# A change to a kernel

A Trainium2 kernel in raw Bass. Each change is traced through the code before it is run; then its result is given, and at the end why.

## The inputs

The reference program's inputs, by name, type and shape:

~~~text
L0_attn_x: float32 [8, 512, 128]
L0_attn_w_in: float32 [128, 128]
L0_attn_log_lambda: float32 [128]
L0_attn_w_out: float32 [128, 128]
L0_attn_D_skip: float32 [128]
L0_attn_ln1_g: float32 [128]
L0_attn_ln1_b: float32 [128]
L0_attn_ln2_g: float32 [128]
L0_attn_ln2_b: float32 [128]
L0_attn_w1: float32 [256, 128]
L0_attn_b1: float32 [256]
L0_attn_w2: float32 [128, 256]
L0_attn_b2: float32 [128]
L0_ffn_router_w: float32 [8, 128]
L0_ffn_w1: float32 [8, 256, 128]
L0_ffn_w2: float32 [8, 128, 256]
L1_attn_Wq: float32 [128, 128]
L1_attn_Wk: float32 [128, 128]
L1_attn_Wv: float32 [128, 128]
L1_attn_Wo: float32 [128, 128]
L1_ffn_gate_w: float32 [128, 8]
L1_ffn_bias: float32 [8]
L1_ffn_up_w: float32 [8, 128, 512]
L1_ffn_up_b: float32 [8, 512]
L1_ffn_down_w: float32 [8, 512, 128]
L1_ffn_down_b: float32 [8, 128]
L1_ffn_sw_up: float32 [128, 512]
L1_ffn_sb_up: float32 [512]
L1_ffn_sw_down: float32 [512, 128]
L1_ffn_sb_down: float32 [128]
~~~

## The kernel

This version passes the check below. Parts that the changes do not touch are left out, as marked.

~~~python
import concourse.bass as bass
from concourse import mybir
from contextlib import ExitStack
F32 = mybir.dt.float32
F32R = mybir.dt.float32r
BF16 = mybir.dt.bfloat16
I32 = mybir.dt.int32
ALU = mybir.AluOpType
ACT = mybir.ActivationFunctionType
AX = mybir.AxisListType
P = 128
B, T = 8, 512
TB = T // P
NT = B * TB
E = 8
F0 = 2
F1 = 4
H, DH = 16, 8
HG = 4
# ... lines 20 to 24 left out
SLOTS = sum(GS)
BODIES = SLOTS // (2 * TB)
RINGB = 4
G = H // HG
SLAB = P // HG
EPS = 1e-5
ZR = 8
NEG = -1e30
BIG = 3e38
LOW = -50.0
VEC = ['L0_attn_log_lambda', 'L0_attn_D_skip', 'L0_attn_ln1_g', 'L0_attn_ln1_b', 'L0_attn_ln2_g',
# ... lines 36 to 41 stand in the diff
    eng.wait_ge(sem, count)
    if not isinstance(count, int):
        eng.sem_inc(wait_apart.pace[eng.engine])
def setup(nc, s, A, sem, sb):
    nat = sb("nat", [P, 10, P])
    vrow = sb("vrow", [NVEC, P])
    uprow = sb("uprow", [E * F1, P])
    rtrow = sb("rtrow", [E, P])
    brow = sb("brow", [1, 2 * P + E])
    sel = sb("sel", [1, 3, P])
    one = sb("one", [1, P])
    stats = sb("stats", [P, NT, 6])
# ... lines 54 to 91 stand in the diff
            pool.memset(s.ident[:, :], 0.0).then_inc(cst, 1)
            pool.memset(s.identb[:, :], 0.0).then_inc(cst, 1)
            pool.memset(s.later[:, :], 0.0).then_inc(cst, 1)
            pool.memset(s.laterT[:, :], 0.0).then_inc(cst, 1)
            pool.memset(s.before[:, :], 1.0).then_inc(cst, 1)
            pool.memset(s.zero[:, :], 0.0).then_inc(cst, 1)
            pool.memset(s.keep[:, :], 1.0).then_inc(cst, 1)
            pool.wait_ge(cst, 7)
            pool.affine_select(out=s.before[:, :], in_=s.before[:, :], compare_op=ALU.is_gt, fill=0.0, base=0,
                               pattern=[[1, P]], channel_multiplier=-1).then_inc(cst, 1)
            for g in range(NG):
                pool.memset(s.keep[:, E * TB * FIRST[g]:E * TB * (FIRST[g] + GROUPS[g]):TB * GROUPS[g]], 0.0).then_inc(cst, 1)
            pool.memset(s.keep[:, E * NT:E * NT + 1], 0.0).then_inc(cst, 1)
            pool.memset(s.onesb[:, :], 1.0).then_inc(cst, 1)
            pool.iota(s.tileno[:, :], pattern=[[1, max(GS)]], base=0, channel_multiplier=0, allow_small_or_imprecise_dtypes=True).then_inc(cst, 1)
            for m in (s.ident, s.identb):
# ... lines 108 to 114 left out
                pool.memset(s.rev[:, e:e + 1], float(E - e)).then_inc(cst, 1)
            pool.memset(s.eps1[:, :], EPS).then_inc(cst, 1)
            pool.memset(s.eps2[:, :], EPS * EPS).then_inc(cst, 1)
            pool.memset(s.low[:, :], LOW).then_inc(cst, 1)
            pool.memset(one[:, :], 1.0).then_inc(cst, 1)
            pool.memset(sel[:, :, :], 0.0).then_inc(cst, 1)
            pool.wait_ge(cst, CONSTANTS)
            selv = sel[:, :, :].rearrange("p r (g c) -> p r g c", g=HG)
            pool.memset(selv[:, 0, :, DH:2 * DH], -1.0).then_inc(cst2, 1)
            pool.memset(selv[:, 1, :, 2 * DH:3 * DH], -1.0).then_inc(cst2, 1)
            pool.memset(selv[:, 1, :, 3 * DH:3 * DH + 2], 1.0).then_inc(cst2, 1)
# ... lines 126 to 150 stand in the diff
                ins.then_inc(chain, 1)
# ... lines 152 to 176 stand in the diff
            pe.transpose(at(4, 0, NVEC), vrow[:, :], s.ident[0:NVEC, 0:NVEC]).then_inc(turned, 1)
            pe.transpose(at(5, 0, E * F1), uprow[:, :], s.ident[0:E * F1, 0:E * F1]).then_inc(turned, 1)
            pe.transpose(at(6, 0, E), rtrow[:, :], s.ident[0:E, 0:E]).then_inc(turned, 1)
            for a, b in ((0, P), (2 * P, 2 * P + E)):
                pe.matmul(at(7, a, b), one[:, :], brow[:, a:b], start=True, stop=True)
            pe.matmul(at(7, P, 2 * P), one[:, :], one[:, :], start=True, stop=True).then_inc(turned, 1)
            for r in range(3):
# ... lines 184 to 193 stand in the diff
    for j in range(TB):
        m = dve.bn_stats(s.st[:, j, :], s.X[:, bass.ds(TB * b + j, 1), :])
    m.then_inc(st_ready, 1)
    wait_apart(dve, st_ready, b + (B * k + 1))
    if isinstance(b, int):
        for j in range(TB):
            m = dve.bn_aggr(s.mv[:, TB * b + j, :], s.st[:, j, :])
        m.then_inc(mv_ready, 2)
        return
    for j in range(TB):
        m = dve.bn_aggr(s.mvt[:, j, :], s.st[:, j, :])
    m.then_inc(mv_ready, 1)
    dve.wait_ge(mv_ready, 2 * b + (2 * B * k + 1))
    dve.tensor_copy(s.mv[:, bass.ds(TB * b, TB), :], s.mvt[:, :, :]).then_inc(mv_ready, 1)
STDS = (0, 2, 2, 4)
EARLY = TB * 3
def scale_roots(act, s, k):
    st_ready, mv_ready, std_ready, done = s.stats_sems
    tiles = slice(0, EARLY if k == 2 else NT)
    act.wait_ge(mv_ready, 2 * B * k + 2 * (EARLY // TB if k == 2 else B))
    act.activation(s.std[:, tiles], s.mv[:, tiles, 1], ACT.Sqrt, bias=s.eps1[:, :]).then_inc(std_ready, 1)
    if k == 0:
        act.activation(s.std2[:, :], s.mv[:, :, 1], ACT.Sqrt, bias=s.eps2[:, :], scale=1.0 + EPS).then_inc(std_ready, 1)
def scales(dve, s, k):
    st_ready, mv_ready, std_ready, done = s.stats_sems
    tiles = slice(0, EARLY if k == 2 else NT)
    dve.wait_ge(std_ready, STDS[k] + 1)
    dve.reciprocal(s.rstd[:, tiles], s.std[:, tiles]).then_inc(done, 1)
    if k == 0:
        dve.wait_ge(std_ready, 2)
        dve.reciprocal(s.rr[:, :], s.std2[:, :]).then_inc(done, 1)
    dve.wait_ge(done, STDS[k] + 1 + (k == 0))
# ... lines 226 to 236 left out
def top_of(dve, s, link, g, k, layer=0):
# ... lines 238 to 243 left out
    link(dve.tensor_reduce(top, L, AX.X, ALU.max))
    link(dve.tensor_tensor(hot, L, bc(top), ALU.is_equal))
    link(dve.tensor_tensor(hot, hot, rev, ALU.mult))
    link(dve.tensor_reduce(gt, hot, AX.X, ALU.max))
# ... lines 248 to 253 left out
def rank(pe, s, g, ps, layer=0):
# ... lines 255 to 257 left out
    pe.matmul(ps[:, 0:n], s.before[:, :], Mb, start=True, stop=True)
    pe.matmul(ps[:, n:2 * n], s.onesb[:, :], Mb, start=True, stop=True).then_inc(s.rank_ps, 1)
def read_rank(dve, s, g, ps, layer=0):
    dve.wait_ge(s.rank_ps, NG * layer + g + 1)
    n = E * TB * GROUPS[g]
    dve.tensor_copy(s.rk[:, 0:2 * n], ps[:, 0:2 * n]).then_inc(s.rank_read, 1)
def place(dve, s, link, g, layer=0):
# ... lines 265 to 269 left out
    before, inside = s.rk[:, 0:n], s.rk[:, n:2 * n]
# ... lines 271 to 278 left out
    link(dve.tensor_tensor_scan(ends, s.keep[:, E * NT:E * NT + E], tot, 0.0, ALU.mult, ALU.add))
# ... lines 280 to 287 left out
    link(dve.tensor_reduce(s.tef[0:1, slots], cmp, AX.X, ALU.add))
    link(dve.tensor_scalar(s.te[0:1, slots], s.tef[0:1, slots], float(E - 1), None, ALU.min))
    for k in range(2):
        hot, gt = s.hot[:, k, tiles, :], s.gt[:, tiles]
        link(dve.tensor_tensor(hot, hot, pos, ALU.mult))
        link(dve.tensor_reduce(gt, hot, AX.X, ALU.add))
# ... lines 294 to 305 left out
def lru_block(nc, s, A, sem, sb):
    def pair(name, shape):
        return [sb(f"{name}{k}", shape) for k in range(2)]
# ... lines 309 to 313 left out
    zeros, zeros_ready = spare[:, (2 * F0 + 2) * T:(2 * F0 + 2) * T + ZR * P], sem("zeros_ready")
    st2, mv2, sd2 = pair("st2", [P, TB, 6]), pair("mv2", [P, TB, 2]), pair("sd2", [P, TB])
    nm1, nmx = sb("nm1", [P, NT]), sb("nmx", [P, NT])
# ... lines 317 to 320 left out
    q = {n: sem(n + "_l") for n in names}
    bank = lambda k: s.ps[:, 512 * k:512 * k + 512]
    psT, psU, psX, psO = ([bank(2 * n), bank(2 * n + 1)] for n in range(4))
# ... lines 324 to 327 left out
    jobs = []
    for half, W in enumerate((s.w1T[:, :, :].rearrange("p e (c d) -> p (e c) d", c=F0), s.w2T[:, :, :])):
        for c in range(0, E * F0, 4):
            jobs.append(([s.stage[:, E * F0 * half + c + k, :] for k in range(4)],
                         W[:, c:c + 4, :].rearrange("p c d -> p (c d)")))
    job_bank = (psX[B % 2], psT[B % 2])
    with nc.Block() as block:
        @block.sync
        def _(sp):
            sp.wait_ge(zeros_ready, 1)
            for g, x in enumerate(s.xslots):
                sp.dma_start(x.rearrange("(p a n) d -> p a (n d)", a=GS[g] // ZR, n=ZR),
                             zeros.unsqueeze(1).broadcast_to([P, GS[g] // ZR, ZR * P])).then_inc(s.zeroed, 16)
            sp.dma_start(s.stage[:, 0:2 * E, :], A['L0_ffn_w1'].rearrange("e (c p) d -> p (e c) d", p=P)).then_inc(s.w0_in, 16)
            sp.dma_start(s.stage[:, 2 * E:4 * E, :].rearrange("p (e c) f -> p e (c f)", e=E),
                         A['L0_ffn_w2'].rearrange("e p f -> p e f")).then_inc(s.w0_in, 16)
            sp.dma_start(s.up[:, :, :], A['L1_ffn_up_w'].rearrange("e p f -> p e f")).then_inc(s.w1_in, 16)
            sp.dma_start(s.down[:, :, :], A['L1_ffn_down_w'].rearrange("e (c p) d -> p (e c) d", p=P)).then_inc(s.w1_in, 16)
            sp.wait_ge(s.zeroed, 16 * NG)
        @block.vector
        def _(dve):
# ... lines 349 to 359 left out
            def second_stats(b):
                k = b % 2
                dve.wait_ge(q["x1_ready"], b + 1)
                for j in range(TB):
                    w = dve.bn_stats(st2[k][:, j, :], x1[k][:, j, :])
                link(w)
                for j in range(TB):
                    w = dve.bn_aggr(mv2[k][:, j, :], st2[k][:, j, :])
# ... lines 368 to 376 left out
            def finish(b):
                dve.wait_ge(q["xb_ready"], b + 1)
                dve.wait_ge(q["mlp_ready"], b + 1)
                dve.tensor_tensor(s.X[:, tiles(b), :].rearrange("p j d -> p (j d)"), psO[b % 2], flat(xb[b % 2]), ALU.add)\
                   .then_inc(q["x_done"], 1)
            def third_scale(b):
                dve.wait_ge(q["sdx_ready"], b + 1)
                link(dve.reciprocal(s.rstd[:, tiles(b)], s.std[:, tiles(b)]))
                dve.scalar_tensor_tensor(nmx[:, tiles(b)], s.mv[:, tiles(b), 0], -1.0, s.rstd[:, tiles(b)], ALU.mult, ALU.mult)\
# ... lines 386 to 390 left out
            def turned(g):
                dve.wait_ge(q["w_turned"], g + 1)
                dve.tensor_copy(jobs[g][1], job_bank[1]).then_inc(q["w_odd"], 1)
            def turn(t):
# ... lines 395 to 409 left out
                if t == B:
                    turned(1)
                if t == B + 1:
                    turned(7)
                if before:
                    finish(t - 1)
                if t == B:
                    turned(3)
                    turned(5)
                if t + 1 < B:
                    recurrence(t + 1)
                if t == RANK - 1:
                    logits(t - 2)
                    dve.wait_ge(q["logit_read"], t - 1)
                    top_of(dve, s, link, 0, 0)
# ... lines 425 to 431 stand in the diff
                turn(t)
            logits(B - 1)
            s.linked = link.count
        @block.gpsimd
        def _(pool):
            def norm(b):
                if b >= 2:
                    pool.wait_ge(q["x1_ready"], b - 1)
                for j in range(TB):
                    t = TB * b + j
                    w = pool.tensor_scalar(u0[b % 2][:, j, :], s.X[:, t, :], s.mv[:, t, 0:1], s.rstd[:, t:t + 1],
                                           ALU.subtract, ALU.mult)
                w.then_inc(q["u0_ready"], 1)
            def outer(b):
# ... lines 446 to 451 left out
                pool.tensor_tensor(xb[k][:, :, :], xb[k][:, :, :], s.X[:, tiles(b), :], ALU.add).then_inc(q["xb_ready"], 1)
            pool.memset(zeros, 0.0).then_inc(zeros_ready, 1)
            pool.wait_ge(s.stats_sems[3], 2)
# ... lines 455 to 468 left out
        def _(act):
            def first_norm(b):
                for j in range(TB):
                    t = TB * b + j
                    w = act.activation(n1[b % 2][:, j, :], s.X[:, t, :], ACT.Identity, bias=nm1[:, t:t + 1], scale=s.rr[:, t:t + 1])
                w.then_inc(q["n1_ready"], 1)
            def input_(b):
                act.wait_ge(q["u_turned"], b + 1)
                act.activation(u1[b % 2][:, :], psT[b % 2], ACT.Identity, bias=s.vec[:, B1V:B1V + 1],
                               scale=s.vec[:, G1:G1 + 1]).then_inc(q["u1_ready"], 1)
            def turned_in(g):
                act.wait_ge(q["w_turned"], g + 1)
                act.copy(jobs[g][1], job_bank[0]).then_inc(q["w_even"], 1)
            def turn(t):
                here, before, third = t < B, 1 <= t <= B, t >= 2
                if before:
                    k = (t - 1) % 2
                    act.wait_ge(q["h_turned"], t)
                    act.activation(h[k][:, :], psT[k], ACT.Identity, bias=s.vec[:, B2V:B2V + 1],
                                   scale=s.vec[:, G2:G2 + 1]).then_inc(q["h_ready"], 1)
                if third:
                    b = t - 2
                    act.wait_ge(s.stats_sems[1], 2 * B + 2 * b + 2)
                    act.activation(s.std[:, tiles(b)], s.mv[:, tiles(b), 1], ACT.Sqrt, bias=s.eps1[:, :]).then_inc(q["sdx_ready"], 1)
                if before:
                    k = (t - 1) % 2
                    for c, ps in enumerate((psU[k], psX[k])):
                        act.wait_ge(q["hid_ready"], F0 * (t - 1) + c + 1)
                        w = act.activation(hm[k][:, c, :], ps, ACT.Relu, bias=s.vec[:, HB + c:HB + c + 1])
                    w.then_inc(q["hm_ready"], 1)
                if t == B:
                    turned_in(0)
# ... lines 501 to 506 left out
                if t == B + 1:
                    turned_in(6)
                if third:
                    act.wait_ge(q["nmx_ready"], b + 1)
                    for j in range(TB * b, TB * b + TB):
                        w = act.activation(s.XN[:, j, :], s.X[:, j, :], ACT.Identity, bias=nmx[:, j:j + 1], scale=s.rstd[:, j:j + 1])
                    w.then_inc(q["xn_ready"], 1)
                if t == B:
                    turned_in(2)
                if third:
                    act.wait_ge(q["xn_turned"], b + 1)
                    act.activation(s.xs[t % 2][:, :], psU[t % 2], ACT.Identity).then_inc(q["xs_ready"], 1)
                if t == B:
# ... lines 520 to 526 stand in the diff
            first_norm(1)
            for t in range(TURNS):
                turn(t)
        @block.tensor
        def _(pe):
            def turn_rows(source, ps, done):
                for j in range(TB):
                    w = pe.transpose(ps[:, j * P:j * P + P], source[:, j, :], s.ident[:, :])
                w.then_inc(done, 1)
            def weight_rows(g):
                if g >= 2:
                    pe.wait_ge(q["w_odd" if g % 2 else "w_even"], g // 2)
                for k, source in enumerate(jobs[g][0]):
                    w = pe.transpose(job_bank[g % 2][:, k * P:k * P + P], source, s.ident[:, :])
                w.then_inc(q["w_turned"], 1)
            def project(b):
                pe.wait_ge(q["u1_ready"], b + 1)
                pe.matmul(psU[b % 2], s.winT[:, :], u1[b % 2][:, :], start=True, stop=True).then_inc(q["up_ready"], 1)
            def turn(t):
# ... lines 546 to 554 left out
                if before:
# ... lines 556 to 558 left out
                    for c, ps in enumerate((psU[k], psX[k])):
                        pe.matmul(ps, s.m1T[:, P + c * P:2 * P + c * P], h[k][:, :], start=True, stop=True).then_inc(q["hid_ready"], 1)
# ... lines 561 to 611 left out
def normalise(dve, s, nb, mu, r, i, chain, count):
    tiles = bass.ds(TB * i, TB)
    dve.tensor_copy(mu[:, :], s.mv[:, tiles, 0])
    dve.tensor_copy(r[:, :], s.rstd[:, tiles])
    dve.tensor_copy(nb[:, :, :], s.X[:, tiles, :]).then_inc(chain, 1)
# ... lines 617 to 621 left out
def route(nc, s, sem):
    tag = "_route"
    nb_ready, turned, xs_ready, xn_ready, logit_ready, logit_read, xf_done, chain = (
        sem(n + tag) for n in ("nb_ready", "turned", "xs_ready", "xn_ready", "logit_ready", "logit_read", "xf_done", "chain"))
# ... lines 626 to 628 left out
    psT = [s.ps[:, 512 * k:512 * k + 512] for k in two]
    psL = [s.ps[:, 512 * (2 + k):512 * (2 + k) + TB * E].rearrange("p (j e) -> p j e", e=E) for k in two]
    psR = [s.ps[:, 512 * (4 + g):512 * (4 + g) + 512] for g in range(NG)]
    with nc.Block() as block:
        @block.vector
        def _(dve):
            def norm(b, k):
                dve.wait_ge(turned, b + 1)
# ... lines 637 to 642 left out
            scales(dve, s, 3)
# ... lines 644 to 653 left out
            wide = [P, NT, E]
# ... lines 655 to 671 left out
            link(dve.tensor_tensor(s.top[:, :, :], s.top[:, :, :], s.gt[:, :].unsqueeze(1).broadcast_to([P, 2, NT]), ALU.mult))
# ... lines 673 to 679 left out
        def _(act):
            act.sem_inc(xn_ready, 2)
            scale_roots(act, s, 3)
            with act.Fori(0, B // 2) as i:
                for k in two:
# ... lines 685 to 687 left out
                    act.wait_ge(turned, b + 3)
# ... lines 689 to 704 left out
        def _(pe):
            def turn(b, k):
                pe.wait_ge(nb_ready, b + 1)
                for j in range(TB):
                    m = pe.transpose(psT[k][:, j * P:j * P + P], nb[k][:, j, :], s.ident[:, :])
                m.then_inc(turned, 1)
            def logits(b, k):
                pe.wait_ge(xs_ready, b + 1)
                pe.wait_ge(logit_read, b + 1)
                for j in range(TB):
                    m = pe.matmul(psL[k][:, j, :], xs[k][:, j * P:j * P + P], s.gateW[:, :], start=True, stop=True)
                m.then_inc(logit_ready, 1)
            pe.sem_inc(turned, 2)
# ... lines 718 to 728 left out
class Sums:
    def __init__(self, sem, layer):
        self.gathered = [sem(f"gathered{w}_{layer}") for w in range(RINGB)]
        self.combined, self.chain, self.links, self.layer = sem(f"combined_{layer}"), sem(f"chain_sums_{layer}"), 0, layer
# ... lines 733 to 743 left out
def combine(dve, s, sums, b, x_done=None):
# ... lines 745 to 753 left out
    xs = s.X[:, TB * b:TB * b + TB, :]
# ... lines 755 to 757 left out
    if sums.layer == 1:
        link(dve.tensor_tensor(acc, acc, s.SH[:, TB * b:TB * b + TB, :], ALU.add))
        link(dve.tensor_reduce(s.mu[0][:, :], acc, AX.X, ALU.max, apply_absolute_value=True))
# ... lines 761 to 769 left out
def experts(nc, s, sem, layer, out=None):
    tag = "x" + str(layer)
    def sems(name, count):
        return [sem(f"{name}{k}{tag}") for k in range(count)]
# ... lines 774 to 780 left out
    sums = s.sums = Sums(sem, layer)
    x_load, loaded, w_ready = s.x_load, 16 * BODIES * layer, sem("w_ready" + tag)
    (x_turned, xT_ready, hid_ready, gelu_done, y_ready, yb_ready) = (
        sem(n + tag) for n in ("x_turned", "xT_ready", "hid_ready", "gelu_done", "y_ready", "yb_ready"))
    x_done = None
    if layer == 1:
        gb_ready, gT_ps, gT_ready, sh_ready, sg_done, sy_ready, sy_read, x_done, x_out = (
            sem(n + tag) for n in ("gb_ready", "gT_ps", "gT_ready", "sh_ready", "sg_done", "sy_ready", "sy_read", "x_done", "x_out"))
    NC = F0 if layer == 0 else F1
    bank = lambda k: s.ps[:, 512 * k:512 * k + 512]
    psT, psY, psH = [bank(0), bank(1)], [bank(2), bank(3)], [bank(4 + k) for k in range(RING)]
    psG, psS = s.ps[0:E + 1, 512 * 6:512 * 7], bank(7)
# ... lines 793 to 805 left out
    with nc.Block() as block:
        @block.sync
        def _(sp):
            def loads(g, n):
# ... lines 810 to 818 left out
            for g in range(NG):
                sp.wait_ge(scattered[g], 16 * 2 * TB * GROUPS[g] * (layer + 1))
                loads(g, 0)
                if g > 0:
                    stores(g - 1, GB[g - 1] - 1)
                with sp.Fori(0, GB[g] - 1) as n:
                    loads(g, n + 1)
                    stores(g, n)
            stores(NG - 1, GB[NG - 1] - 1)
            if layer == 1:
                for b in range(B):
                    sp.wait_ge(x_done, b + 1)
                    sp.dma_start(out[b].rearrange("(j p) d -> p j d", p=P), s.X[:, TB * b:TB * b + TB, :]).then_inc(x_out, 16)
# ... lines 832 to 844 left out
        def _(act):
            act.sem_inc(gelu_done, RING)
            def shared(b):
                for c in range(NC):
# ... lines 849 to 851 left out
                    act.activation(s.hs[b % 2][:, c, :], psH[c % 2], ACT.Gelu, bias=s.vec[:, SBU + c:SBU + c + 1]).then_inc(sg_done, 1)
# ... lines 853 to 881 left out
        def _(dve):
# ... lines 883 to 890 left out
            def turned(i, r):
# ... lines 892 to 959 left out
        def _(pe):
# ... lines 961 to 970 left out
            def shared_first(b, c):
                pe.wait_ge(sg_done, NC * b + (c + 1))
                pe.matmul(psH[c % 2], s.swup[:, c * P:c * P + P], s.xf[:, T * b:T * b + T], start=True, stop=True).then_inc(sh_ready, 1)
# ... lines 974 to 1047 left out
def attention(nc, s, sem, sb):
# ... lines 1049 to 1052 left out
    q = {n: sem(n + "_t") for n in names}
    qk_in = [sem(f"qk_in{g}") for g in range(G)]
    kept = [sem(f"kept{k}") for k in range(2)]
# ... lines 1056 to 1065 left out
    st_ready, mv_ready, std_ready, done = s.stats_sems
    nb, xs = s.nb[0], s.xs[0]
    bank = lambda k: s.ps[:, 512 * k:512 * k + 512]
# ... lines 1069 to 1072 left out
    NU, TWO_TILES = len(units), 3
# ... lines 1074 to 1077 left out
    with nc.Block() as block:
# ... lines 1079 to 1108 left out
        def _(pool):
            def norm_in(b, used):
                wait_apart(pool, q["turned"], used)
                tiles = bass.ds(TB * b, TB)
                pool.tensor_copy(s.mu[0][:, :], s.mv[:, tiles, 0]).then_inc(q["ln_in"], 1)
                pool.tensor_copy(s.r[0][:, :], s.rstd[:, tiles]).then_inc(q["ln_in"], 1)
                pool.tensor_copy(nb[:, :, :], s.X[:, tiles, :]).then_inc(q["ln_in"], 1)
# ... lines 1116 to 1176 left out
        def _(dve):
# ... lines 1178 to 1180 left out
            dve.tensor_copy(KZ[:, :, :].rearrange("p h (t c) -> p (h t) c", c=P),
                            s.zero[:, :].unsqueeze(1).broadcast_to([P, H * TB, P])).then_inc(q["slabs"], 1)
            dve.wait_ge(q["slabs"], 2)
            for g in range(HG):
                rows = slab(g)
                dve.tensor_scalar(KZ[rows, g:H:HG, :].rearrange("p h (t c) -> p h t c", c=P),
                                  s.zero[rows, :].unsqueeze(1).unsqueeze(1).broadcast_to([SLAB, G, TB, P]), s.sgn[rows, 2:3], None, ALU.add)\
                   .then_inc(q["slabs"], 1)
            dve.tensor_copy(identr[:, :], s.ident[:, :])
            dve.tensor_copy(Mc[:, :, :], s.zero[:, :].unsqueeze(1).broadcast_to([P, TB, P])).then_inc(q["slabs"], 1)
            scales(dve, s, 2)
            normalise(dve, s, nb, s.mu[1], s.r[1], 0, q["ln_in"], 1).then_inc(q["nb_ready"], 1)
            dve.wait_ge(q["slabs"], 7)
            def lower(b, k, ps):
                dve.wait_ge(q["high_ready"], 2 * b + (k + 1))
                dve.scalar_tensor_tensor(low[k][:, :], high[k][:, :].bitcast(F32), -1.0, ps, ALU.mult, ALU.add)\
                   .then_inc(q["p_ready"], 1)
            def maxima(n, gg, u):
                dve.wait_ge(q["s_ready"], NU * n + (u + 1))
                odd = (NU * gg + u) % 2
                ps = s.ps[:, 1024 * odd:1024 * odd + 1024]
                top = m[:, HG * gg:HG * gg + HG, :]
                if u == TWO_TILES:
                    tops = top[:, :, 0:3:2].rearrange("p g t -> p t g")
                    w = dve.tensor_reduce(tops, ps.rearrange("p (t g k) -> p t g k", t=2, g=HG), AX.X, ALU.max)
                else:
                    w = dve.tensor_reduce(top[:, :, (TB + 1, 3, TB, None, 1)[u]],
                                          ps.rearrange("p (t g k) -> p g t k", t=2, g=HG), AX.XY, ALU.max)
                w.then_inc(q["s_read"], 1)
            def negate(n, gg):
# ... lines 1211 to 1216 left out
                hi, lo = rows[:, :, :, 3 * DH], rows[:, :, :, 3 * DH + 1]
# ... lines 1218 to 1223 left out
            def divide(pair, half):
                dve.wait_ge(q["ot_ps"], pair + 1)
                v = MISC.rearrange("p (t l c) -> p t l c", l=2, c=2 * DH)
                dve.reciprocal(s.rd[:, :, :], v[:, :, :, DH]).then_inc(q["rd_ready"], 1)
                dve.wait_ge(q["rd_ready"], pair + 1)
                dst = AT[:, :, :].rearrange("p t (g a l d) -> p (t g) a l d", g=HG, a=2, l=2)[:, :, half, :, :]
                dve.tensor_tensor(dst, v[:, :, :, 0:DH], s.rd[:, :, :].unsqueeze(3).broadcast_to([P, TB * HG, 2, DH]), ALU.mult)\
                   .then_inc(q["a_ready"], 1)
            def finish(b):
                dve.wait_ge(q["wo_ps"], b + 1)
                out = s.X[:, bass.ds(TB * b, TB), :]
# ... lines 1235 to 1238 left out
            def body(b, first, last):
                more = not last
                for gg in range(G):
# ... lines 1242 to 1265 left out
                    elif gg == 0 and not first:
# ... lines 1267 to 1270 left out
                    elif gg == 3:
                        next_stats(b - 1)
                if first:
                    dve.wait_ge(std_ready, STDS[3])
                    dve.reciprocal(s.rstd[:, EARLY:NT], s.std[:, EARLY:NT]).then_inc(done, 1)
# ... lines 1276 to 1292 left out
        def _(act):
            act.sem_inc(q["e_ready"], 2)
            scale_roots(act, s, 2)
            def to_xs(b):
                act.wait_ge(q["turned"], b + 1)
                act.activation(xs[:, :], MISC, ACT.Identity).then_inc(q["xs_ready"], 1)
            def upper(b, k, ps):
# ... lines 1300 to 1302 left out
                act.activation(high[k][:, :], ps, ACT.Identity).then_inc(q["high_ready"], 1)
# ... lines 1304 to 1306 left out
            def exps(n, gg, first, end):
                for c in range(first, end):
# ... lines 1309 to 1311 left out
                    act.activation(Pb[:, NCH * (gg % 2) + c, :], bank(4 + c % 2), ACT.Exp, bias=s.low[:, :], scale=DH ** -0.5)\
# ... lines 1313 to 1346 left out
            act.activation(s.std[:, EARLY:NT], s.mv[:, EARLY:NT, 1], ACT.Sqrt, bias=s.eps1[:, :]).then_inc(std_ready, 1)
# ... lines 1348 to 1356 left out
        def _(pe):
            def turn_in(b):
                pe.wait_ge(q["nb_ready"], b + 1)
                for j in range(TB):
                    w = pe.transpose(MISC[:, j * P:j * P + P], nb[:, j, :], s.ident[:, :])
                w.then_inc(q["turned"], 1)
            def project(b, k, ps):
                pe.wait_ge(q["xs_ready"], b + 1)
                pe.matmul(ps, s.qkT[:, 1 if k == KEY else 0, :], xs[:, :], start=True, stop=True).then_inc(q["p_ps"], 1)
# ... lines 1366 to 1369 left out
            def row_scores(n, gg, u, b):
# ... lines 1371 to 1373 left out
                for k, (qt, kt) in enumerate(units[u]):
                    ps = bank(2 * ((NU * gg + u) % 2) + k).rearrange("p (g k) -> p g k", g=HG)
                    last = pe.matmul(ps, Q[:, gg, qt * P:qt * P + P], KZ[:, HG * gg:HG * gg + HG, kt * P:kt * P + P],
                                     start=True, stop=qt != kt)
                    if qt == kt:
                        last = pe.matmul(ps, s.identb[:, :], s.later[:, :].unsqueeze(1).broadcast_to([P, HG, P]),
# ... lines 1380 to 1386 left out
            def weights(n, gg, first, end, masked):
                if first == 0:
                    pe.wait_ge(q["q2_ready"], n + 1)
                for c in range(first, end):
                    pe.wait_ge(q["e_ready"], NCH * n + (c + 1))
                    ps = bank(4 + c % 2)
                    for g, kt, col in chunks[c]:
                        w = pe.matmul(ps[:, col:col + T - kt * P], KZ[:, HG * gg + g, kt * P:kt * P + P],
                                      Q2[gg % 2][:, kt * P:T], start=True, stop=not masked)
                        if masked:
                            w = pe.matmul(ps[:, col:col + P], s.identb[:, :], s.laterT[:, :], start=False, stop=True)
# ... lines 1398 to 1412 left out
            def turn(pair):
                pe.wait_ge(q["o_ready"], pair + 1)
                for t in range(TB):
                    w = pe.transpose(MISC[:, t * P:t * P + P], OT[:, t * P:t * P + P], s.ident[:, :])
                w.then_inc(q["ot_ps"], 1)
            def turn_out(b):
                pe.wait_ge(q["a_ready"], 2 * b + 2)
                for t in range(TB):
                    w = pe.transpose(MISC[:, t * P:t * P + P], AT[:, t, :], s.ident[:, :])
# ... lines 1422 to 1427 left out
            def body(b, first, last, ahead):
                more = not last
                for gg in range(G):
# ... lines 1431 to 1460 left out
                    if n1:
                        if gg == 0 and more:
                            pe.wait_ge(q["p_ready"], 2 * b + 4)
                        elif gg == 1 and not first:
                            pe.wait_ge(q["af_ready"], b)
                        elif gg == 2 and not first:
                            pe.wait_ge(q["x_done"], b)
                        elif gg == 3 and ahead:
                            pe.wait_ge(q["xs_ready"], b + 3)
                        elif gg == 3:
# ... lines 1471 to 1479 left out
                    elif gg == 0 and before:
# ... lines 1481 to 1491 left out
                    elif gg == 1 and not first:
                        pe.wait_ge(q["q2_ready"], n + 2)
                        output(b - 1)
                    elif gg == 2 and more:
                        pe.wait_ge(q["a_ready"], 2 * b + 1)
                        values_in(b + 1)
                    elif gg == 3 and ahead:
# ... lines 1499 to 1527 left out
def build(nc, A, out):
    with ExitStack() as ctx:
        def allocator(stack):
            return lambda name, shape, dt=F32: stack.enter_context(nc.sbuf_tensor(name, shape, dt))
        def sem(name):
            return ctx.enter_context(nc.semaphore(name))
        sb = allocator(ctx)
        wait_apart.pace = {e.engine: sem(f"pace_{n}") for n, e in
                     (("dve", nc.vector), ("sp", nc.sync), ("pool", nc.gpsimd))}
        def own_buffers(stage):
            with ExitStack() as own:
                stage(nc, s, sem, allocator(own))
# ... lines 1540 to 1546 stand in the diff
        s.junk, s.low = sb("junk", [P, 1]), sb("low", [P, 1])
        s.vec, s.upb, s.rT, s.gateW = sb("vec", [P, NVEC]), sb("upb", [P, E * F1]), sb("rT", [P, E]), sb("gateW", [P, E])
        s.bcast, s.sgn, s.lam = sb("bcast", [P, 2 * P + E]), sb("sgn", [P, 3]), sb("lam", [P, T])
        s.dskip, s.winT, s.m1T, s.m2T = sb("dskip", [P, P]), sb("winT", [P, P]), sb("m1T", [P, 3 * P]), sb("m2T", [P, 4 * P])
        s.zero = sb("zero", [P, P])
        s.before, s.onesb = sb("before", [P, P], BF16), sb("onesb", [P, P], BF16)
        s.keep, s.tileno = sb("keep", [P, E * NT + E]), sb("tileno", [1, max(GS)])
        s.xslots, s.yslots = ([nc.dram_tensor(f"{n}slots{g}", (GS[g] * P, P), F32, kind="Internal").ap() for g in range(NG)]
                              for n in "xy")
        s.zeroed, s.w0_in, s.w1_in = sem("slots_zeroed"), sem("w0_in"), sem("w1_in")
        s.x_load = [sem(f"x_load{r}") for r in range(2)]
        s.stats_sems = [sem(f"stats_{n}") for n in ("st", "mv", "std", "done")]
        s.warmed = sem("warmed")
        s.route_sems = [sem(f"route_{n}") for n in ("exp_in", "exp_ready", "mb_ready", "rank_ps")]
        s.mb_ready, s.rank_ps = s.route_sems[2:4]
        s.rank_read, s.placed, s.route_chain = (sem(n) for n in ("rank_read", "placed", "route_chain"))
        s.scattered = [sem(f"scattered{g}") for g in range(NG)]
        s.qkT = sb("qkT", [P, 2, P])
        s.down9 = sb("down9", [E + 1, P])
        s.up, s.down = sb("up", [P, E, F1 * P]), sb("down", [P, E * F1, P])
        s.swup, s.swdn = sb("swup", [P, F1 * P]), sb("swdn", [P, F1, P])
        s.st, s.mvt, s.mv = sb("st", [P, TB, 6]), sb("mvt", [P, TB, 2]), sb("mv", [P, NT, 2])
        s.std, s.std2, s.rstd, s.rr = (sb(n, [P, NT]) for n in ("std", "std2", "rstd", "rr"))
# ... lines 1570 to 1573 left out
        def ffn(layer, start):
            with ExitStack() as own:
                fs = allocator(own)
                s.XN = fs(f"XN{layer}", [P, NT, P])
                if layer == 1:
                    s.xf = fs("xf", [P, B * T])
                    s.SH = fs("SH", [P, NT, P])
                    s.hs = [fs(f"hs{k}", [P, F1, T]) for k in range(2)]
                    s.wg = fs("wg", [P, 2, NT, E])
                s.L, s.hot = fs(f"L{layer}", [P, NT, E]), fs(f"hot{layer}", [P, 2, NT, E])
                s.gt = fs(f"gt{layer}", [P, NT])
                s.gate9, s.gb = fs(f"gate9{layer}", [P, NT, E + 1]), fs(f"gb{layer}", [P, TB, E + 1])
                s.gT, s.te = fs(f"gT{layer}", [E + 1, T]), fs(f"te{layer}", [1, SLOTS], I32)
                s.tef, s.cmp = fs(f"tef{layer}", [1, SLOTS]), fs(f"cmp{layer}", [1, max(GS), E])
                s.Mb = fs(f"Mb{layer}", [P, E * NT], BF16)
                s.C, s.tot, s.ends = fs(f"C{layer}", [P, E * NT]), fs(f"tot{layer}", [P, NG * E]), fs(f"ends{layer}", [P, NG * E])
# ... lines 1590 to 1598 left out
                experts(nc, s, sem, layer, out)
        s.top, s.slot = sb("top", [P, 2, NT]), sb("slot", [P, 2, NT], I32)
        s.acc, s.YG = sb("acc", [P, TB, P]), sb("YG", [P, RINGB * TB, 2, P])
        with ExitStack() as early:
# ... lines 1603 to 1605 left out
            def first_stages():
                own_buffers(lambda nc, s, sem, sb: setup(nc, s, A, sem, sb))
                own_buffers(lambda nc, s, sem, sb: lru_block(nc, s, A, sem, sb))
            ffn(0, first_stages)
        own_buffers(attention)
        ffn(1, lambda: route(nc, s, sem))
_INS = ['L0_attn_x', 'L0_attn_w_in', 'L0_attn_log_lambda', 'L0_attn_w_out', 'L0_attn_D_skip', 'L0_attn_ln1_g', 'L0_attn_ln1_b', 'L0_attn_ln2_g', 'L0_attn_ln2_b', 'L0_attn_w1', 'L0_attn_b1', 'L0_attn_w2', 'L0_attn_b2', 'L0_ffn_router_w', 'L0_ffn_w1', 'L0_ffn_w2', 'L1_attn_Wq', 'L1_attn_Wk', 'L1_attn_Wv', 'L1_attn_Wo', 'L1_ffn_gate_w', 'L1_ffn_bias', 'L1_ffn_up_w', 'L1_ffn_up_b', 'L1_ffn_down_w', 'L1_ffn_down_b', 'L1_ffn_sw_up', 'L1_ffn_sb_up', 'L1_ffn_sw_down', 'L1_ffn_sb_down']
def kernel(**inputs):
# ... lines 1614 to 1619 left out
    for name in _INS:
        a = _np.ascontiguousarray(inputs[name])
        arrays[f"in_{name}_dram"] = a
        args[name] = nc.dram_tensor(f"in_{name}_dram", a.shape, _mybir.dt.from_np(a.dtype), kind="ExternalInput").ap()
# ... lines 1624 to 1627 left out
~~~

## The check

Each version is built for the chip and then run in the instruction-level simulator with its race detector on. The run must end, and the outputs must be finite and agree with the reference within bounds. A version can fail by a data race, a semaphore race, a deadlock, NaN or inf, wrong values, a read of memory that it has not written, or a refusal by the build. The simulator fills memory that was never written with NaN and refuses most reads of bytes that still belong to an earlier tile.

## Change 1, to the kernel above

~~~diff
--- before.py
+++ after.py
@@ -36,6 +36,8 @@
        'L0_attn_ln2_b', 'L0_attn_b1', 'L1_ffn_sb_up']
 LAM, DSK, G1, B1V, G2, B2V, HB, SBU = 0, 1, 2, 3, 4, 5, 6, 8
 NVEC = 12
+PIECES = 4
+PIECE = NT // PIECES
 class Shared:
     pass
 def wait_apart(eng, sem, count):
@@ -54,38 +56,29 @@
     lamc = sb("lamc", [P, 2])
     win = sb("win", [P, P])
     x_in = s.x_in
-    w_in = sem("w_in")
+    w_soon, w_late = sem("w_soon"), sem("w_late")
     cst, cst2, chain, lam_in, win_r = (sem(n) for n in ("cst", "cst2", "chain_setup", "lam_in", "win_r"))
     turned, evac_a, evac_v = sem("turned"), sem("evac_a"), sem("evac_v")
     jobs = [([nat[:, k, :] for k in (1, 2, 3)], s.m1T[:, :]),
+            ([win[:, :]], s.winT[:, :]),
             ([nat[:, k, :] for k in (4, 5, 8, 9)], s.m2T[:, :]),
-            ([nat[:, k, :] for k in (6, 7)], s.qkT[:, :, :].rearrange("p k (d h) -> p k h d", h=H)),
-            ([win[:, :]], s.winT[:, :])]
-    HEADS = 2
+            ([nat[:, k, :] for k in (6, 7)], s.qkT[:, :, :].rearrange("p k (d h) -> p k h d", h=H))]
+    SCALED, MIXED, HEADS = 1, 2, 3
     with nc.Block() as block:
         @block.sync
         def _(sp):
-            sp.dma_start(s.X[:, :, :], A['L0_attn_x'].rearrange("b (j p) d -> p (b j) d", p=P)).then_inc(x_in, 16)
-            for k, name in enumerate(VEC):
-                r = [0, 1, 2, 3, 4, 5, 6, 8][k]
-                a = A[name].rearrange("(c p) -> c p", p=P)
-                sp.dma_start(vrow[r:r + a.shape[0], :], a).then_inc(w_in, 16)
-            sp.dma_start(uprow[:, :], A['L1_ffn_up_b'].rearrange("e (c p) -> (e c) p", p=P)).then_inc(w_in, 16)
-            sp.dma_start(nat[:, 0, :], A['L0_attn_w_in']).then_inc(w_in, 16)
-            sp.dma_start(nat[:, 1, :], A['L0_attn_w_out']).then_inc(w_in, 16)
-            sp.dma_start(nat[:, 2:4, :], A['L0_attn_w1'].rearrange("(c p) d -> p c d", p=P)).then_inc(w_in, 16)
-            sp.dma_start(nat[:, 4:6, :], A['L0_attn_w2'].rearrange("p (c d) -> p c d", c=2)).then_inc(w_in, 16)
+            for k in range(PIECES):
+                sp.dma_start(s.X[:, PIECE * k:PIECE * k + PIECE, :].rearrange("p (b j) d -> p b j d", j=TB),
+                             A['L0_attn_x'][PIECE // TB * k:PIECE // TB * (k + 1)].rearrange("b (j p) d -> p b j d", p=P))\
+                  .then_inc(x_in[k], 16)
             for k, name in enumerate(['L1_attn_Wq', 'L1_attn_Wk', 'L1_attn_Wv', 'L1_attn_Wo']):
-                sp.dma_start(nat[:, 6 + k, :], A[name]).then_inc(w_in, 16)
-            sp.dma_start(rtrow[:, :], A['L0_ffn_router_w']).then_inc(w_in, 16)
-            sp.dma_start(brow[:, 0:P], A['L0_attn_b2'].rearrange("(a n) -> a n", a=1)).then_inc(w_in, 16)
-            sp.dma_start(brow[:, 2 * P:2 * P + E], A['L1_ffn_bias'].rearrange("(a n) -> a n", a=1)).then_inc(w_in, 16)
-            sp.dma_start(s.down9[0:E, :], A['L1_ffn_down_b']).then_inc(w_in, 16)
-            sp.dma_start(s.down9[E:E + 1, :], A['L1_ffn_sb_down'].rearrange("(a n) -> a n", a=1)).then_inc(w_in, 16)
-            sp.dma_start(s.gateW[:, :], A['L1_ffn_gate_w']).then_inc(w_in, 16)
-            sp.dma_start(s.swup[:, :], A['L1_ffn_sw_up']).then_inc(w_in, 16)
-            sp.dma_start(s.swdn[:, :, :], A['L1_ffn_sw_down'].rearrange("(c p) d -> p c d", p=P)).then_inc(w_in, 16)
-        loads = len(VEC) + 17
+                sp.dma_start(nat[:, 6 + k, :], A[name]).then_inc(w_late, 16)
+            sp.dma_start(s.down9[0:E, :], A['L1_ffn_down_b']).then_inc(w_late, 16)
+            sp.dma_start(s.down9[E:E + 1, :], A['L1_ffn_sb_down'].rearrange("(a n) -> a n", a=1)).then_inc(w_late, 16)
+            sp.dma_start(s.gateW[:, :], A['L1_ffn_gate_w']).then_inc(w_late, 16)
+            sp.dma_start(s.swup[:, :], A['L1_ffn_sw_up']).then_inc(w_late, 16)
+            sp.dma_start(s.swdn[:, :, :], A['L1_ffn_sw_down'].rearrange("(c p) d -> p c d", p=P)).then_inc(w_late, 16)
+        SOON, LATE = len(VEC) + 8, 9
         CONSTANTS = 20 + NG + E
         @block.gpsimd
         def _(pool):
@@ -126,25 +119,39 @@
             pool.memset(selv[:, 2, :, 3 * DH:3 * DH + 2], 1.0).then_inc(cst2, 1)
         @block.scalar
         def _(act):
-            act.wait_ge(evac_v, 2)
+            for k, name in enumerate(VEC):
+                r = [0, 1, 2, 3, 4, 5, 6, 8][k]
+                a = A[name].rearrange("(c p) -> c p", p=P)
+                act.dma_start(vrow[r:r + a.shape[0], :], a).then_inc(w_soon, 16)
+            act.dma_start(uprow[:, :], A['L1_ffn_up_b'].rearrange("e (c p) -> (e c) p", p=P)).then_inc(w_soon, 16)
+            act.dma_start(rtrow[:, :], A['L0_ffn_router_w']).then_inc(w_soon, 16)
+            act.dma_start(brow[:, 0:P], A['L0_attn_b2'].rearrange("(a n) -> a n", a=1)).then_inc(w_soon, 16)
+            act.dma_start(brow[:, 2 * P:2 * P + E], A['L1_ffn_bias'].rearrange("(a n) -> a n", a=1)).then_inc(w_soon, 16)
+            act.dma_start(nat[:, 0, :], A['L0_attn_w_in']).then_inc(w_soon, 16)
+            act.dma_start(nat[:, 1, :], A['L0_attn_w_out']).then_inc(w_soon, 16)
+            act.dma_start(nat[:, 2:4, :], A['L0_attn_w1'].rearrange("(c p) d -> p c d", p=P)).then_inc(w_soon, 16)
+            act.dma_start(nat[:, 4:6, :], A['L0_attn_w2'].rearrange("p (c d) -> p c d", c=2)).then_inc(w_soon, 16)
+            act.wait_ge(turned, 5)
+            act.copy(s.vec[:, :], s.ps[:, 4 * 512:4 * 512 + NVEC]).then_inc(evac_a, 1)
+            act.wait_ge(evac_a, 1)
             act.activation(lamc[:, 0:1], s.vec[:, LAM:LAM + 1], ACT.Sigmoid).then_inc(lam_in, 1)
-            for g in range(0, len(jobs), 2):
+            scale_roots(act, s, 0)
+            for g in (0, MIXED):
                 act.wait_ge(turned, 5 + g + 1)
-                w = P * len(jobs[g][0])
-                turned_in = s.ps[:, (g % 4) * 512:(g % 4) * 512 + w]
-                if g == HEADS:
-                    turned_in = turned_in.rearrange("p (k h d) -> p k h d", k=2, d=DH)
-                act.copy(jobs[g][1], turned_in).then_inc(evac_a, 1)
+                act.copy(jobs[g][1], s.ps[:, g * 512:g * 512 + P * len(jobs[g][0])]).then_inc(evac_a, 1)
         @block.vector
         def _(dve):
-            dve.wait_ge(x_in, 16)
-            for j in range(NT):
-                w = dve.bn_stats(stats[:, j, :], s.X[:, j, :])
-            w.then_inc(s.stats_sems[0], B)
-            dve.wait_ge(s.stats_sems[0], B)
-            for j in range(NT):
-                w = dve.bn_aggr(s.mv[:, j, :], stats[:, j, :])
-            w.then_inc(s.stats_sems[1], 2 * B)
+            for k in range(PIECES + 1):
+                if k < PIECES:
+                    dve.wait_ge(x_in[k], 16)
+                    for j in range(PIECE * k, PIECE * k + PIECE):
+                        w = dve.bn_stats(stats[:, j, :], s.X[:, j, :])
+                    w.then_inc(s.stats_sems[0], B // PIECES)
+                if k > 0:
+                    dve.wait_ge(s.stats_sems[0], B // PIECES * k)
+                    for j in range(PIECE * (k - 1), PIECE * k):
+                        w = dve.bn_aggr(s.mv[:, j, :], stats[:, j, :])
+                    w.then_inc(s.stats_sems[1], 2 * B // PIECES)
             n = [0]
             def chained(ins):
                 n[0] += 1
@@ -152,25 +159,28 @@
                 dve.wait_ge(chain, n[0])
             bank = lambda k, w: s.ps[:, k * 512:k * 512 + w]
             dve.wait_ge(turned, 5)
-            dve.tensor_copy(s.vec[:, :], bank(4, NVEC)).then_inc(evac_v, 1)
             dve.tensor_copy(s.upb[:, :], bank(5, E * F1)).then_inc(evac_v, 1)
             dve.tensor_copy(s.rT[:, :], bank(6, E)).then_inc(evac_v, 1)
             dve.tensor_copy(s.bcast[:, :], bank(7, 2 * P + E)).then_inc(evac_v, 1)
             dve.tensor_copy(s.sgn[:, :], s.ps[:, 4 * 512 + 64:4 * 512 + 67]).then_inc(evac_v, 1)
-            dve.wait_ge(evac_v, 5)
+            dve.wait_ge(evac_v, 4)
+            dve.wait_ge(evac_a, 1)
             dve.wait_ge(lam_in, 1)
             chained(dve.memset(s.lam[:, :], 1.0))
             chained(dve.tensor_scalar(s.lam[:, :], s.lam[:, :], lamc[:, 0:1], None, ALU.mult))
             chained(dve.tensor_scalar(lamc[:, 1:2], lamc[:, 0:1], -1.0, 1.0, ALU.mult, ALU.add))
             dve.tensor_scalar(win[:, :], nat[:, 0, :], lamc[:, 1:2], None, ALU.mult).then_inc(win_r, 1)
             dve.tensor_scalar(s.dskip[:, :], s.ident[:, :], s.vec[:, DSK:DSK + 1], None, ALU.mult).then_inc(chain, 1)
-            for g in range(1, len(jobs), 2):
+            scales(dve, s, 0)
+            for g in (SCALED, HEADS):
                 dve.wait_ge(turned, 5 + g + 1)
-                w = P * len(jobs[g][0])
-                dve.tensor_copy(jobs[g][1], s.ps[:, (g % 4) * 512:(g % 4) * 512 + w]).then_inc(evac_v, 1)
+                turned_in = s.ps[:, g * 512:g * 512 + P * len(jobs[g][0])]
+                if g == HEADS:
+                    turned_in = turned_in.rearrange("p (k h d) -> p k h d", k=2, d=DH)
+                dve.tensor_copy(jobs[g][1], turned_in).then_inc(evac_v, 1)
         @block.tensor
         def _(pe):
-            pe.wait_ge(w_in, 16 * loads)
+            pe.wait_ge(w_soon, 16 * SOON)
             pe.wait_ge(cst, CONSTANTS)
             pe.wait_ge(cst2, 4)
             at = lambda k, a, b: s.ps[:, k * 512 + a:k * 512 + b]
@@ -184,10 +194,12 @@
                 m = pe.matmul(at(4, 64 + r, 65 + r), sel[:, r, :], one[:, 0:1], start=True, stop=True)
             m.then_inc(turned, 1)
             for g, (sources, _) in enumerate(jobs):
-                if g == len(jobs) - 1:
+                if g == SCALED:
                     pe.wait_ge(win_r, 1)
+                elif g == MIXED:
+                    pe.wait_ge(w_late, 16 * LATE)
                 for k, src in enumerate(sources):
-                    m = pe.transpose(at(g % 4, k * P, k * P + P), src, s.ident[:, :])
+                    m = pe.transpose(at(g, k * P, k * P + P), src, s.ident[:, :])
                 m.then_inc(turned, 1)
 def batch_stats(dve, s, b, k):
     st_ready, mv_ready, std_ready, done = s.stats_sems
@@ -425,7 +437,6 @@
                     top_of(dve, s, link, 0, 1)
                 if t == RANK:
                     place(dve, s, link, 0)
-            scales(dve, s, 0)
             dve.scalar_tensor_tensor(nm1[:, :], s.mv[:, :, 0], -1.0, s.rr[:, :], ALU.mult, ALU.mult).then_inc(q["nm1_ready"], 1)
             recurrence(0)
             for t in range(TURNS):
@@ -520,7 +531,6 @@
                     turned_in(4)
                 if t + 2 < B:
                     first_norm(t + 2)
-            scale_roots(act, s, 0)
             act.wait_ge(q["nm1_ready"], 1)
             first_norm(0)
             input_(0)
@@ -1540,7 +1550,7 @@
         s = Shared()
         s.ps = ctx.enter_context(nc.psum_tensor("ps", [P, 8 * 512], F32))
         s.X = sb("X", [P, NT, P])
-        s.x_in = sem("x_in")
+        s.x_in = [sem(f"x_in{k}") for k in range(PIECES)]
         s.ident, s.identb = sb("ident", [P, P]), sb("identb", [P, P], BF16)
         s.later, s.laterT = sb("later", [P, P], BF16), sb("laterT", [P, P], BF16)
         s.rev, s.eps1, s.eps2 = sb("rev", [P, E]), sb("eps1", [P, 1]), sb("eps2", [P, 1])
~~~

### Trace

**Step 1. The hunks.**
- Constants: `PIECES = 4`, `PIECE = 32 // 4 = 8` tiles.
- `setup` head: `w_in` splits into `w_soon` and `w_late`. `jobs` is reordered: 0 m1T, 1 winT (`SCALED`), 2 m2T (`MIXED`), 3 qkT (`HEADS`). `s.X` loads in four DMAs on `x_in[k]`. SP keeps nine late loads. `SOON, LATE = 16, 9`.
- ACT and DVE: ACT issues the early loads, copies `s.vec` out of bank 4 on `evac_a`, runs `scale_roots(act, s, 0)`, and evacuates banks 0 and 2. DVE statistics go piecewise.
- DVE: the `s.vec` copy is gone; waits become `evac_v >= 4` and `evac_a >= 1`; `scales(dve, s, 0)` is added; DVE evacuates banks 1 and 3. PE starts on `w_soon`.
- PE job loop: `win_r` before g=1, `w_late` before g=2, bank `g`.
- `lru_block`: `scales(dve, s, 0)` and `scale_roots(act, s, 0)` are removed.
- `build`: `s.x_in` becomes four semaphores.

**Step 2. X loads.** For k=0, tiles 0:8 take batches `2*0:2*1`. For k=3, tiles 24:32 take batches 6:8. Both sides have the form `p b j d` = [128, 2, 4, 128], and the partition comes from dim 0. Tile `4b+j` lands where it did before. Each DMA has its own semaphore, waited at 16, so no count is shared.

**Step 3. Load counts.** ACT issues 8 `VEC` loads plus `uprow`, `rtrow`, two `brow`, and `nat` 0, 1, 2:4, 4:6. That is 16, equal to `len(VEC) + 8`, and PE waits for 256. SP issues 4 + 5 = 9 on `w_late`, and PE waits for 144. The sum 25 equals the old `len(VEC) + 17`. Both waits are full totals. A plain load from ACT is an HWDGE transfer without cast, which is legal.

Is late data read too soon? Job 0 reads `nat` 1, 2, 3 (soon). Job 2 reads `nat` 4, 5, 8, 9 and job 3 reads 6, 7, both behind `pe.wait_ge(w_late, 16 * LATE)`. DVE reads `nat[:, 0, :]` after `turned >= 5`, which follows PE's `w_soon` wait. The late loads close on that PE wait.

**Step 4. Piecewise statistics.**
- k=0: stats of tiles 0..7, `stats_sems[0]` = 2.
- k=1: stats of 8..15 (to 4), wait `>= 2`, aggregate 0..7, `stats_sems[1]` = 4.
- k=3: stats of 24..31 (to 8), wait `>= 6`, aggregate 16..23 (to 12).
- k=4: wait `>= 8`, aggregate 24..31 (to 16).

The totals 8 = `B` and 16 = `2 * B` match the old ones. Each wait value is a value the semaphore takes exactly, from one FIFO engine. The aggregate's read of `stats` is ordered by a semaphore each time.

**Step 5. The moved `scale_roots` and `scales`.** ACT waits `mv_ready >= 16` (`2*B*0 + 2*B`), writes `s.std` and `s.std2`, and raises `std_ready` to 2. Its biases `s.eps1` and `s.eps2` are Pool memsets counted in `cst`. ACT has passed `turned >= 5`, which follows `pe.wait_ge(cst, CONSTANTS)`, so they are written. DVE waits `std_ready >= 1`, then `>= 2`, and ends with `done >= 2`. In `lru_block` the removed calls carried these waits only; the `nm1` instruction on DVE still follows `done >= 2` in its own stream, and `first_norm` waits on `nm1_ready`.

**Step 6. Is there a cycle?** ACT order: `turned>=5`, copy, Sigmoid (`lam_in`), `mv_ready>=16`, roots, `turned>=6`, `turned>=8`. DVE order: statistics, `turned>=5`, `lam_in`, `win_r`, `scales`, `turned>=7`, `turned>=9`. PE: `turned` 1..5, job 0 (6), `win_r`, job 1 (7), `w_late`, jobs 2 and 3 (8, 9). `win_r` is raised before `scales`, and `mv_ready` before DVE's first wait on PE. Every wait has a producer that does not depend on it, so the streams end.

**Step 7. Bank 4: who reads it, and what orders them?** PE writes `vrow` transposed at `at(4, 0, NVEC)` and the three `sel` products at `at(4, 64 + r, 65 + r)`; the last raises `turned` to 5. Before the change DVE alone read both regions. Now there are two readers:
- ACT: `act.wait_ge(turned, 5)`, then `act.copy(s.vec[:, :], s.ps[:, 4 * 512:4 * 512 + NVEC])`, columns 2048..2059, all 128 partitions.
- DVE: `dve.wait_ge(turned, 5)`, copies from banks 5, 6, 7, then `dve.tensor_copy(s.sgn[:, :], s.ps[:, 4 * 512 + 64:4 * 512 + 67])`, columns 2112..2114, all 128 partitions.

Both ranges lie in bank 4 (2048..2559) and in all four quadrants. Does any wait stand between them? ACT waits on nothing from DVE before its copy: the old `act.wait_ge(evac_v, 2)` is removed, and its first wait on DVE is `mv_ready`, after the copy. DVE's `dve.wait_ge(evac_a, 1)` comes two lines after the `s.sgn` copy, so it orders only what follows. Both reads hang on `turned >= 5` alone.

Do two reads of different columns matter? The Trainium skill, in "PSUM — Partial Sum Buffer", states that two engines on one bank and quadrant at once collide, a ScalarE read with a VectorE read included and at disjoint columns too, and that guarding must go by bank and quadrant. On many schedules DVE is still busy with statistics and arrives later, but that is timing, not order. The pair is an unordered PSUM bank conflict.

**Step 8. Remaining PSUM and SBUF accesses.** Bank 0 is read by ACT after `turned>=6`, bank 1 by DVE after 7, bank 2 by ACT after 8, bank 3 by DVE after 9; each bank has one writer and one reader. The `HEADS` view has 256 columns as k=2, h=16, d=8, and matches the destination. The Sigmoid reads `s.vec` after `act.wait_ge(evac_a, 1)`, when only one increment can exist. On DVE, `evac_a >= 1` is met first by that same copy, since ACT completes in FIFO order; later increments arrive unordered with this wait but come from the same stream. The `s.dskip` instruction therefore sees `s.vec` written. Other users of `s.x_in`, if any, lie in lines left out.

**Step 9. Weighing.** Counts, shapes and waits close in steps 2 to 6 and 8. The missing order in bank 4 holds on every schedule, and it is met early, right after `turned` reaches 5 in `setup`. It is a read against a read, so it fails only as a bank conflict, which the check lists among data races. The forecast is a data race on PSUM bank 4 between ACT's `s.vec` copy and DVE's `s.sgn` copy.

Verdict before the run: it fails with a data race (chance of passing: 14 in 100).

### Result

The version failed with a data race.

~~~text
PsumBankConflict: PSUM bank conflict (core 0): Activation READ(ps) and the earlier DVE READ(ps) both use PSUM bank 4, partitions 0-31, and nothing orders them: the earlier instruction is DVE instruction #68 and engine Activation is only synchronized with DVE instructions through #0.
Prior Instruction I-218 : DVE TensorCopy out=[dt.float32@sgn_set:[[3, 128], [1, 3]]] in=[dt.float32@ps_set+2112:[[4096, 128], [1, 3]]]  update:S[evac_v]++1
Current Instruction I-130 : ACT TensorCopy wait:S[turned]>=5 out=[dt.float32@vec_set:[[12, 128], [1, 12]]] in=[dt.float32@ps_set+2048:[[4096, 128], [1, 12]]]  update:S[evac_a]++1
~~~

## Trying a fix

Step 7 found this fault. ACT I-130 is the `s.vec` copy at +2048; DVE I-218, instruction #68, is the `s.sgn` copy at +2112, both in bank 4. The repair moves `dve.wait_ge(evac_a, 1)` before the `s.sgn` copy, adding no semaphore or count.

~~~diff
--- before.py
+++ after.py
@@ -163,7 +163,7 @@
             dve.tensor_copy(s.rT[:, :], bank(6, E)).then_inc(evac_v, 1)
             dve.tensor_copy(s.bcast[:, :], bank(7, 2 * P + E)).then_inc(evac_v, 1)
+            dve.wait_ge(evac_a, 1)
             dve.tensor_copy(s.sgn[:, :], s.ps[:, 4 * 512 + 64:4 * 512 + 67]).then_inc(evac_v, 1)
             dve.wait_ge(evac_v, 4)
-            dve.wait_ge(evac_a, 1)
             dve.wait_ge(lam_in, 1)
             chained(dve.memset(s.lam[:, :], 1.0))
~~~

The first `evac_a` increment completes ACT's bank 4 read before DVE may start its own. ACT reaches that copy after `turned >= 5` alone, so no cycle forms. Later `evac_a` increments follow ACT's own wait for the first, so the count is safe, and `evac_v` still reaches 4. The remaining risk is a second fault later in the moved statistics or weight copies, whose printed counts close. Chance of passing: 88 in 100.

The patched version passed the check.

The run confirms that the moved wait closes the pair and that no second fault lay behind it in the simulator; the patched version was not run on a chip. The patch cures the fault: ACT's read ends before DVE's `s.sgn` copy starts. It gives up only the overlap of these two copies. The passing run does not prove each part of the change by itself.

## Why change 1 failed

The Trainium skill, in "PSUM — Partial Sum Buffer", gives the rule: two engines must not touch one bank and quadrant at once, even two readers of disjoint columns. In the original kernel DVE made both copies out of bank 4 and was its only reader in `setup`. A chip would be harmed whenever the two reads overlap in time: that page reports status 1004 and mostly wrong data for colliding readers (not run).

The trace in hindsight. Step 7 decided it: it names the pair, the bank and the columns. Its remark that DVE "arrives later" on many schedules was a guess; in the failing run DVE's read came first.

Step 8 is partly false: "later increments arrive unordered with this wait" holds for the bank 0 copy only. The bank 2 copy waits for `turned >= 8`, which follows `win_r`, raised after DVE's wait. Its appeal to FIFO completion was not needed: `act.wait_ge(evac_a, 1)` stands between the `s.vec` copy and ACT's later increments, so the first increment is that copy's. Other users of `s.x_in` were left open. The patched version passes with the left-out lines unchanged, which settles that doubt for the checker only.

To carry over. When a PSUM evacuation moves from one engine to another, list every other access to the same bank, reads of other columns included. Check that each pair of accesses from two engines is ordered, or that the two use different banks or different quadrants of the bank.
